# A change to a kernel

A Trainium2 kernel in raw Bass. Each change is traced through the code before it is run; then its result is given, and at the end why.

## The inputs

The reference program's inputs, by name, type and shape:

~~~text
x: float32 [8, 256, 128]
ctx_1024: float32 [8, 512, 128]
g_xattn: float32 [1]
g_ffn: float32 [1]
L0_xattn_ln_gamma: float32 [128]
L0_xattn_ln_beta: float32 [128]
L0_xattn_w_q: float32 [128, 1024]
L0_xattn_w_kv: float32 [128, 2048]
L0_xattn_w_out: float32 [1024, 128]
L0_xattn_b_out: float32 [128]
L0_xattn_gate: float32 [1]
L0_ffn_gate_w: float32 [128, 8]
L0_ffn_w1: float32 [8, 128, 512]
L0_ffn_w2: float32 [8, 512, 128]
~~~

## The kernel

This version passes the check below. Parts that the changes do not touch are left out, as marked.

~~~python
from contextlib import ExitStack
import concourse.bass as bass
from concourse import mybir
F32 = mybir.dt.float32
F32R = mybir.dt.float32r
F16 = mybir.dt.float16
BF16 = mybir.dt.bfloat16
U32 = mybir.dt.uint32
ALU = mybir.AluOpType
ACT = mybir.ActivationFunctionType
AX = mybir.AxisListType
P = 128
def gated_block(nc, x, ctx_1024, g_xattn, g_ffn, ln_gamma, ln_beta, w_q, w_kv, w_out, b_out, gate,
                gate_w, w1, w2, out):
    B, SQ, D = x.shape
    SK = ctx_1024.shape[1]
    INNER = w_q.shape[1]
    DH = 64
    H = INNER // DH
    PAIRS = H // 2
    QT = SQ // P
    KT = SK // P
    TT = B * QT
    E, _, F = w1.shape
    FT = F // P
    CAP = 160
# ... lines 27 to 30 left out
    KQ = SK + SQ
    BQ, BK, AK, AQ = 0, SQ, KQ, KQ + SK
    STW = 2 * KQ
    H_QLO, H_KHI, H_QHI, H_KLO, H_QHI2 = 0, SQ, SQ + SK, 2 * SQ + SK, 2 * KQ
    HLW = 2 * KQ + SQ
    LIFT = 0.875
    AHEAD = 4
    BUFS = AHEAD
# ... lines 39 to 42 left out
    with ExitStack() as ctx:
# ... lines 44 to 61 left out
        cT_hi = sb("cT_hi", [P, SK], F32R)
        cT_lo = sb("cT_lo", [P, SK], F32R)
        HL = sb("HL", [P, 2, HLW], F32R)
        ST = sb("ST", [P, BUFS, 2, STW], F32R)
        VH = sb("VH", [P, KT, H, DH + 2], F16)
# ... lines 67 to 72 left out
        MX = sb("MX", [P, 2, 2, QT], F32)
# ... lines 74 to 76 left out
        O = sb("O", [P, QT, INNER], F32)
        OT = sb("OT", [P, QT * PAIRS, P], F32)
# ... lines 79 to 126 left out
        psM = pb("psM", [P, QT, 512])
# ... lines 128 to 165 left out
        kq_hi_done = sem("kq_hi_done")
        kq_lo_done = sem("kq_lo_done")
        stack_in = [sem(f"stack_in{i}") for i in range(BUFS)]
        smax_psum = sem("smax_psum")
        max_done = sem("max_done")
        mt_psum = sem("mt_psum")
# ... lines 172 to 175 left out
        score_psum = sem("score_psum")
        exp_done = sem("exp_done")
# ... lines 178 to 223 left out
        def is_last(b):
            return isinstance(b, int) and b == B - 1
        def is_first(b):
            return isinstance(b, int) and b == 0
# ... lines 228 to 232 left out
        def stack_value(b, hp):
            return b * (64 * PAIRS // BUFS) + 64 * (hp // BUFS + 1)
        def mrow_value(b, hp):
            return b * (32 * PAIRS // 2) + 32 * (hp // 2 + 1)
        def v_group(b, hp):
            if hp < KT:
                return (b, 1, hp)
            return None if is_last(b) else (b + 1, 0, hp - KT)
        OT_STEPS = {4: (0, 0), 6: (0, 1), 0: (1, 2), 1: (1, 3)}
        def ot_group(b, hp):
            if hp not in OT_STEPS or (is_first(b) and OT_STEPS[hp][0]):
                return (b, 2) if is_last(b) and hp == PAIRS - 1 else None
# ... lines 245 to 247 left out
        def next_pair(b, hp, k):
            return (b, hp + k) if hp + k < PAIRS else (b + 1, hp + k - PAIRS)
        HALF = INNER // 2
        W_PARTS = [(c, half) for half in range(2) for c in (1, 0, 2)]
        def w_cols(part):
            c, half = W_PARTS[part]
            return slice(c * INNER + half * HALF, c * INNER + (half + 1) * HALF)
# ... lines 255 to 263 left out
        def kq_banks(j):
            if j in (1, 3):
                return psS[0][:, 0:SK], psS[1][:, 0:SQ]
            return psKQ[:, 0:SK], psKQ[:, SK:KQ]
        V_BANKS = [psX, psO, psX, psO]
# ... lines 269 to 277 left out
        def _(sp):
            def load_w(part):
                c, half = W_PARTS[part]
                cols = slice(half * HALF, (half + 1) * HALF)
# ... lines 282 to 295 left out
            def stacks(b, hp):
                j = b * PAIRS + hp
                buf, par = hp % BUFS, hp % 2
                sp.wait_ge(kq_lo_done, 2 * j + 2)
                sp.wait_ge(kq_hi_done, 2 * j + 2)
                if not (is_first(b) and hp < BUFS):
                    sp.wait_ge(score_psum, 4 * j - 4 * (BUFS - 1))
                for h in range(2):
                    parts = HL[64 * h:64 * h + 64, par, :].bitcast(F32)
                    both = bass.AP(parts.tensor, parts.offset, [parts.ap[0], [SQ, 2], [1, KQ]])
                    sp.dma_start(ST[0:64, buf, h, :].bitcast(F32).rearrange("p (g n) -> p g n", g=2), both)\
                      .then_inc(stack_in[buf], 16)
                    sp.dma_start(ST[64:128, buf, h, AK:STW].bitcast(F32), parts[:, H_KLO:H_KLO + KQ])\
                      .then_inc(stack_in[buf], 16)
            def max_rows(b, hp):
                j = b * PAIRS + hp
                buf, par = hp % BUFS, hp % 2
                sp.wait_ge(mrow_done, j + 1)
                for qt in range(QT):
                    dst = ST[64:66, buf, :, BQ + P * qt:BQ + P * qt + P].bitcast(F32)
                    sp.dma_start(dst, MROW[4 * qt:4 * qt + 4, par, :].bitcast(F32))\
                      .then_inc(mrow_in[par], 16)
            def x1_store(b):
                sp.wait_ge(x1_done, B - 1 + QT if is_last(b) else b + 1)
                sp.dma_start(out_b[b], x_now).then_inc(x1_out, 16)
            for hp in range(AHEAD - 1):
# ... lines 322 to 324 left out
            stacks(0, AHEAD - 1)
# ... lines 326 to 328 left out
            def batch(b):
                for j, hp in slots(b):
                    if hp == 0 and not is_last(b):
                        sp.wait_ge(ctxt_psum, b + 1)
                        sp.dma_start(ctx_raw[:], ctx_t[b + 1]).then_inc(ctx_in, 16)
                    if not (is_last(b) and hp + 1 >= PAIRS):
                        max_rows(*next_pair(b, hp, 1))
                    if not (is_last(b) and hp + AHEAD >= PAIRS):
                        stacks(*next_pair(b, hp, AHEAD))
# ... lines 338 to 342 left out
                    if is_last(b) and hp >= PAIRS - AHEAD:
                        if hp == PAIRS - AHEAD:
                            sp.wait_ge(kq_psum, B * PAIRS)
                        for e in (2 * (hp + AHEAD - PAIRS), 2 * (hp + AHEAD - PAIRS) + 1):
# ... lines 347 to 350 left out
            for i in range(3):
                tiles = slice(4 * i, min(4 * i + 4, ST_TILES))
# ... lines 353 to 356 left out
        def _(pool):
# ... lines 358 to 363 left out
            pool.memset(ST[:].bitcast(F32)[64:128, :, :, BQ:BK], LIFT).then_inc(stack_consts, 1)
# ... lines 365 to 368 left out
            pool.memset(ST[:].bitcast(F32)[64:128, :, :, BK:AK], 1.0).then_inc(stack_consts, 1)
# ... lines 370 to 396 left out
            for i in range(2):
                half_rows = slice(i * SLOTS // 2, (i + 1) * SLOTS // 2)
# ... lines 399 to 420 left out
                        pool.tensor_tensor(PLO[:, par, h, :], P32[:, h, :], PHI[:, par, h, :],
                                           ALU.subtract).then_inc(plo_done, 1)
                    if is_first(b) and hp >= BIAS_STEP:
                        pool.wait_ge(bo_scaled, 1)
                        for i in range(4 * (hp - BIAS_STEP), 4 * (hp - BIAS_STEP) + 4, 2):
                            pool.tensor_tensor(X1[:, i:i + 2, :], X1[:, i:i + 2, :],
                                               bo[:].unsqueeze(1).to_broadcast([P, 2, D]), ALU.add).then_inc(x_biased, 1)
                    if hp == MOMENTS_STEP and not is_first(b):
                        token_rstd(b - 1)
                    if hp == RANKS_STEP and not is_first(b):
                        scatter(b - 1)
            each_batch(pool, batch)
            token_rstd(B - 1)
            scatter(B - 1)
            pool.wait_ge(x1_out, 16 * B)
            pool.wait_ge(target_done, 2)
            for t in range(ST_TILES):
                pool.wait_ge(final_done, t + 1)
                pool.indirect_dma_start(out=out_rows, out_offset=bass.IndirectOffsetOnAxis(target[:, t:t + 1], 0),
                                        in_=yrows[:, t, :], in_offset=None, bounds_check=TT * P - 1,
                                        oob_is_err=False).then_inc(out_done, 16)
        @block.scalar
        def _(act):
            def split_w(part):
                cs = w_cols(part)
                act.wait_ge(w_in[part], 16)
                act.activation(w_hi[:, cs], wraw[:, cs], ACT.Copy).then_inc(w_hi_done, 1)
            def xt_hi(i):
                t0, t1 = XCHUNKS[i]
                act.wait_ge(xt_psum, i + 1)
                if i == 0:
                    act.wait_ge(small_in, 32)
                if i:
                    act.wait_ge(xt_lo_done, i)
                act.activation(x_stage(i), x_bank(i)[:, 0:P * (t1 - t0)], ACT.Identity, bias=beta[:, 0:1],
                               scale=gamma[:, 0:1]).then_inc(xt_f32, 1)
                act.wait_ge(xt_f32, i + 1)
                act.activation(xT_hi[:, P * t0:P * t1], x_stage(i), ACT.Copy).then_inc(xt_hi_done, 1)
            def ctxt_hi(b):
                act.wait_ge(ctxt_psum, b + 1)
                act.activation(cT_hi[:], psX[:], ACT.Copy).then_inc(ctxt_hi_done, 1)
            def kq_hi(b, hp):
                j = b * PAIRS + hp
                act.wait_ge(kq_psum, j + 1)
# ... lines 465 to 470 stand in the diff
                    act.activation(HL[:, hp % 2, H_QHI:H_QHI + SQ], q_psum, ACT.Copy).then_inc(kq_hi_done, 1)
                else:
                    act.activation(HL[:, hp % 2, H_KHI:H_KHI + KQ], psKQ[:, 0:KQ], ACT.Copy).then_inc(kq_hi_done, 1)
                act.activation(HL[:, hp % 2, H_QHI2:H_QHI2 + SQ], q_psum, ACT.Copy).then_inc(kq_hi_done, 1)
            def max_row(b, hp):
                j = b * PAIRS + hp
                act.wait_ge(mt_psum, j + 1)
                if not (is_first(b) and hp < 2):
                    act.wait_ge(mrow_in[hp % 2], mrow_value(*back(b, hp, 2)))
                act.activation(MROW[:, hp % 2, :], psKQ[0:4 * QT, KQ:KQ + P], ACT.Copy).then_inc(mrow_done, 1)
            def v_hi(b, half, kt, bank=psX):
                n = b * 2 * KT + half * KT + kt
                act.wait_ge(v_psum, n + 1)
                act.activation(VH[:, kt, 8 * half:8 * half + 8, 0:DH],
                               bank[:].rearrange("p (h d) -> p h d", d=DH), ACT.Copy).then_inc(v_hi_done, 1)
            def tokt_copy(b, bank=psX):
                act.wait_ge(tokt_psum, b + 1)
                act.activation(tT[:], bank[:, 0:QT * P], ACT.Copy).then_inc(tokt_done, 1)
            def router_exp(b):
                act.wait_ge(route, b * ROUTE + 2)
                act.activation(lexp[:], cand[:], ACT.Exp).then_inc(lexp_done, 1)
            def ot_copy(b, i, bank=psX):
                act.wait_ge(ot_psum, b * 4 + i + 1)
                if i < 2 and not is_first(b):
                    act.wait_ge(proj_psum, b)
                act.activation(OT[:, 4 * i:4 * i + 4, :], bank[:].rearrange("p (t c) -> p t c", c=P),
                               ACT.Copy).then_inc(ot_done, 1)
            def exps(j, c, first_pairs):
                h = c // 2
                act.wait_ge(score_psum, 4 * j + c + 1)
                if not (first_pairs):
                    act.wait_ge(plo_done, 2 * j - 2 + h + 1)
                act.activation(P32[:, h, 512 * (c % 2):512 * (c % 2) + 512], psS[c % 2][:], ACT.Exp,
                               scale=SCALE).then_inc(exp_done, 1)
            split_w(0)
            ctxt_hi(0)
            xt_hi(0)
            split_w(1)
            split_w(2)
            for hp in range(AHEAD):
                kq_hi(0, hp)
                v_hi(0, 0, hp, V_BANKS[hp])
                if hp == 1:
                    for part in range(3, 6):
# ... lines 515 to 520 left out
            def batch(b):
                for j, hp in slots(b):
# ... lines 523 to 525 left out
                    if not (is_last(b) and hp + 1 >= PAIRS):
                        max_row(*next_pair(b, hp, 1))
                    if not (is_last(b) and hp + AHEAD >= PAIRS):
                        kq_hi(*next_pair(b, hp, AHEAD))
# ... lines 530 to 545 left out
                    if hp == CTX_STEP and not is_last(b):
# ... lines 547 to 559 left out
            for e in range(E):
                if e == LATE_ROWS:
                    rows_in(2)
                for i in range(2):
# ... lines 564 to 566 left out
                    act.activation(hT[:, e % 2, 2 * i:2 * i + 2, :],
                                   psM[:, i, 0:2 * CAP].rearrange("p (f c) -> p f c", f=2), ACT.Relu).then_inc(h_done, 1)
        @block.vector
        def _(dve):
            stats_count = [0]
            def moments(t0, t1):
                n = stats_count[0]
                for t in range(t0, t1):
                    dve.bn_stats(stats[:, t, :], X1[:, t, :]).then_inc(stats_done, 1)
                for t in range(t0, t1):
                    dve.wait_ge(stats_done, n + t - t0 + 1)
                    dve.bn_aggr(mv[:, t, :], stats[:, t, :]).then_inc(mv_done, 1)
                dve.wait_ge(mv_done, n + t1 - t0)
                stats_count[0] = n + t1 - t0
            def both_variances(t0, t1):
                dve.tensor_scalar(vv[:, t0:t1], mv[:, t0:t1, 1], 1.0 + EPS, EPS * EPS, ALU.mult, ALU.add)\
                   .then_inc(vv_done, 1)
            def split_w(part):
                cs = w_cols(part)
                dve.wait_ge(w_hi_done, part + 1)
                dve.tensor_tensor(w_lo[:, cs], wraw[:, cs], w_hi[:, cs].bitcast(F32), ALU.subtract).then_inc(w_lo_done, 1)
            def xn(i):
                if i >= 2:
                    dve.wait_ge(rstd_done, 3)
                for t in range(*XCHUNKS[i]):
                    dve.tensor_scalar(OT[:, t, :], X1[:, t, :], mv[:, t, 0:1], rstd[:, t:t + 1], ALU.subtract,
                                      ALU.mult).then_inc(xn_done, 1)
            def xt_lo(i):
                t0, t1 = XCHUNKS[i]
                dve.wait_ge(xt_hi_done, i + 1)
                dve.tensor_tensor(xT_lo[:, P * t0:P * t1], x_stage(i), xT_hi[:, P * t0:P * t1].bitcast(F32),
                                  ALU.subtract).then_inc(xt_lo_done, 1)
            def ctxt_lo(b):
                dve.wait_ge(ctxt_hi_done, b + 1)
                dve.tensor_tensor(cT_lo[:], psX[:], cT_hi[:].bitcast(F32), ALU.subtract).then_inc(ctxt_lo_done, 1)
            def kq_lo(b, hp):
                j = b * PAIRS + hp
                dve.wait_ge(kq_hi_done, 2 * j + 2)
                hl = HL[:, hp % 2, :]
                k_psum, q_psum = kq_banks(j) if is_first(b) else kq_banks(0)
                dve.tensor_tensor(hl[:, H_KLO:H_KLO + SK], k_psum,
                                  hl[:, H_KHI:H_KHI + SK].bitcast(F32), ALU.subtract).then_inc(kq_lo_done, 1)
                dve.tensor_tensor(hl[:, H_QLO:H_QLO + SQ], q_psum,
                                  hl[:, H_QHI:H_QHI + SQ].bitcast(F32), ALU.subtract).then_inc(kq_lo_done, 1)
            def v_lo(b, half, kt, bank=psX):
                n = b * 2 * KT + half * KT + kt
# ... lines 613 to 629 stand in the diff
                                         op1=ALU.subtract).then_inc(mxs_lo_done, 1)
            def normalise_heads(b, hp, start_of_all):
                j = b * PAIRS + hp
                sums = psO[:, 0:2 * QT * (DH + 1)].rearrange("p (g d) -> p g d", d=DH + 1)
                dve.wait_ge(pv_done, 2 * j + 2)
                dve.reciprocal(rden[:, hp % 2, :], sums[:, :, DH]).then_inc(rden_done, 1)
                dve.wait_ge(rden_done, j + 1)
                if hp % 2 == 0 and not is_first(b):
                    dve.wait_ge(ot_psum, b * 4 - 4 + hp // 2 + 1)
                if start_of_all:
                    dve.wait_ge(scattered, 32)
                o = O[:, :, P * hp:P * hp + P].rearrange("p q (h d) -> p h q d", h=2)
                dve.tensor_tensor(o, sums[:, :, 0:DH].rearrange("p (h q) d -> p h q d", h=2),
                                  rden[:, hp % 2, :].rearrange("p (h q) -> p h q", h=2).unsqueeze(3)
                                  .to_broadcast([P, 2, QT, DH]), ALU.mult).then_inc(norm_done, 1)
            def add_attention(b, banks=None):
                dve.wait_ge(proj_psum, b + 1)
                dve.wait_ge(x_biased, TT // 2)
                dve.wait_ge(scattered, 32 + b * 16 * QT)
                if banks:
                    for q, bank in enumerate(banks):
                        dve.scalar_tensor_tensor(out=x_now[:, q, :], in0=bank[:, 0:D], scalar=gscale[:, 0:1],
                                                 in1=X1[:, b * QT + q, :], op0=ALU.mult, op1=ALU.add).then_inc(x1_done, 1)
                    return
                dve.scalar_tensor_tensor(out=x_now, in0=psX[:, 0:QT * D].rearrange("p (q d) -> p q d", q=QT),
                                         scalar=gscale[:, 0:1], in1=X1[:, bass.ds(b * QT, QT), :], op0=ALU.mult,
                                         op1=ALU.add).then_inc(x1_done, 1)
            def token_moments(b):
                dve.wait_ge(x1_done, B - 1 + QT if is_last(b) else b + 1)
                dve.tensor_copy(mark[:], gscale[:])
                for q in range(QT):
                    dve.bn_stats(stats[:, q, :], x_now[:, q, :]).then_inc(stats_done, 1)
                dve.wait_ge(stats_done, TT + b * QT + QT)
                dve.tensor_copy(mark[:], gscale[:])
                for q in range(QT):
                    dve.bn_aggr(mv[:, q, :], stats[:, q, :]).then_inc(mv_done, 1)
                dve.wait_ge(mv_done, TT + b * QT + QT)
                dve.tensor_scalar(vv[:, 0:QT], mv[:, 0:QT, 1], EPS, None, ALU.add).then_inc(vv_done, 1)
            def tokens(b):
                dve.wait_ge(rstd_done, 3 + b + 1)
                for q in range(QT):
                    dve.tensor_scalar(tok[:, q, :], x_now[:, q, :], mv[:, q, 0:1], rstd[:, q:q + 1], ALU.subtract,
                                      ALU.mult).then_inc(tok_done, 1)
            def wide(a):
                return a.unsqueeze(2).to_broadcast([P, QT, E])
            def choose(b):
# ... lines 676 to 678 left out
                dve.tensor_reduce(lmax[:], lg, AX.X, ALU.max).then_inc(route, 1)
# ... lines 680 to 682 left out
                dve.scalar_tensor_tensor(out=winners[:], in0=cand[:], scalar=0.0, in1=iota_e[:], op0=ALU.is_equal,
                                         op1=ALU.mult).then_inc(route, 1)
                dve.wait_ge(route, n + 3)
                dve.tensor_reduce(first[:], winners[:], AX.X, ALU.min).then_inc(route, 1)
                dve.wait_ge(route, n + 4)
                dve.tensor_tensor(hot, iota_e[:], wide(first[:]), ALU.is_equal).then_inc(route, 1)
            def place(b):
                n = b * ROUTE
                ranks = ps_ranks.rearrange("p (t e) -> p t e", e=E)
                dve.wait_ge(pos_psum, b + 1)
                dve.tensor_tensor(rank[:], ranks[:, 0:QT, :], taken[:].unsqueeze(1).to_broadcast([P, QT, E]), ALU.add)\
                   .then_inc(route, 1)
                dve.wait_ge(route, n + 6)
                dve.tensor_tensor(taken[:], ranks[:, QT, :], taken[:], ALU.add).then_inc(route, 1)
                dve.tensor_tensor(rank_hot[:], rank[:], hot, ALU.mult).then_inc(route, 1)
                dve.wait_ge(lexp_done, b + 1)
                dve.tensor_reduce(lsum[:], lexp[:], AX.X, ALU.add).then_inc(route, 1)
                dve.wait_ge(route, n + 8)
                dve.tensor_reduce(pos[:], rank_hot[:], AX.X, ALU.add).then_inc(route, 1)
                dve.tensor_scalar(slotf[:], first[:], float(CAP), float(E * CAP - 1), ALU.mult, ALU.add).then_inc(route, 1)
                dve.wait_ge(route, n + 9)
                dve.reciprocal(prob1[:], lsum[:]).then_inc(route, 1)
                dve.wait_ge(route, n + 11)
                dve.tensor_scalar(over[:], pos[:], float(CAP), DROPPED, ALU.is_gt, ALU.mult).then_inc(route, 1)
                dve.tensor_tensor(pos[:], slotf[:], pos[:], ALU.add).then_inc(route, 1)
                dve.wait_ge(route, n + 12)
                dve.tensor_scalar(row[:, :, R_PROB], prob1[:], tgates[:, 2:3], None, ALU.mult).then_inc(route, 1)
                dve.tensor_copy(row[:, :, R_ID], ids[:, bass.ds(b * QT, QT)]).then_inc(route, 1)
                dve.wait_ge(route, n + 16)
                dve.tensor_tensor(slot_now[:], pos[:], over[:], ALU.add).then_inc(slot_done, 1)
            dve.wait_ge(x_in, 16)
            moments(0, QT)
            both_variances(0, QT)
            split_w(0)
            dve.wait_ge(rstd_done, 1)
            xn(0)
            ctxt_lo(0)
            xt_lo(0)
            split_w(1)
            split_w(2)
            for hp in range(2):
                kq_lo(0, hp)
                v_lo(0, 0, hp, V_BANKS[hp])
            dve.wait_ge(x_rest_in, 16)
# ... lines 727 to 743 stand in the diff
            dve.wait_ge(ident_zero, 4)
# ... lines 745 to 757 stand in the diff
                        xt_lo(X_STEPS[hp])
                    if is_first(b) and 0 <= hp < 3:
                        xn(hp + 2)
                    if hp == PROJECT_STEP and not is_first(b):
                        add_attention(b - 1)
                    if hp == CTX_STEP:
                        v_lo(*v_group(b, hp))
                    if hp == LOGITS_STEP and not is_first(b):
                        dve.wait_ge(logit_psum, b)
                    if hp == RANKS_STEP and not is_first(b):
                        dve.wait_ge(pos_psum, b)
                    if not (is_first(b) and hp == 0):
                        normalise_heads(*back(b, hp, 1), is_first(b) and hp == 1)
                    if hp == LOGITS_STEP and not is_first(b):
# ... lines 772 to 780 stand in the diff
                        ctxt_lo(b + 1)
                    if is_first(b) and hp == BIAS_STEP - 1:
                        dve.wait_ge(bo_in, 16)
                        dve.tensor_scalar(bo[:], bo[:], gscale[:, 0:1], None, ALU.mult).then_inc(bo_scaled, 1)
                    if hp == MOMENTS_STEP and not is_first(b):
                        token_moments(b - 1)
                    if hp == TOK_STEP and not is_first(b):
                        tokens(b - 1)
            each_batch(dve, batch)
            normalise_heads(B - 1, PAIRS - 1, False)
            add_attention(B - 1, [psX, psM[:, 0]])
            token_moments(B - 1)
            tokens(B - 1)
            choose(B - 1)
            place(B - 1)
            for i in range(3):
                dve.wait_ge(xe_in[i], 16)
            dve.tensor_scalar(empty[:], xe[:, :, R_ID], 0.0, DROPPED, ALU.is_equal, ALU.mult).then_inc(target_done, 1)
            dve.wait_ge(target_done, 1)
            dve.scalar_tensor_tensor(out=target[:], in0=xe[:, :, R_ID], scalar=-1.0, in1=empty[:], op0=ALU.add,
                                     op1=ALU.add).then_inc(target_done, 1)
            def y_rows(i):
                dve.wait_ge(yrow_psum, i + 1)
                for n in range(2):
                    t = 2 * i + n
                    dve.scalar_tensor_tensor(out=yrows[:, t, :], in0=psS[i % 2][:, P * n:P * n + P],
                                             scalar=xe[:, t, R_PROB:R_PROB + 1], in1=xe[:, t, R_X:R_X + D],
                                             op0=ALU.mult, op1=ALU.add).then_inc(final_done, 1)
            for e in range(E):
                dve.wait_ge(y_psum, e + 1)
                dve.tensor_copy(yT[:, e * CAP:(e + 1) * CAP], [psO, psX][e % 2][:, 0:CAP]).then_inc(y_done, 1)
                for i in range(OUT_GROUPS):
                    if ROWS_AFTER[i] == e:
                        y_rows(i)
        @block.tensor
        def _(pe):
            def matmul3(dst, hi_l, lo_l, hi_r, lo_r):
                pe.matmul(dst, hi_l, hi_r, start=True, stop=False)
                pe.matmul(dst, hi_l, lo_r, start=False, stop=False)
                return pe.matmul(dst, lo_l, hi_r, start=False, stop=True)
            x_free = [None]
            def wait_x(free_when):
                if x_free[0]:
                    pe.wait_ge(*x_free[0])
                x_free[0] = free_when
            def ctx_transposes(b):
                pe.wait_ge(ctx_in, 16 * b + 16)
                wait_x((ctxt_lo_done, b + 1))
                for kt in range(KT):
                    last = pe.transpose(psX[:, P * kt:P * kt + P], ctx_raw[:, kt, :], ident[:])
                last.then_inc(ctxt_psum, 1)
            def k_project(b, hp):
                j = b * PAIRS + hp
                if not (is_first(b) and hp < 2):
                    pe.wait_ge(kq_lo_done, 2 * j - 2 if is_first(b) and hp < AHEAD else 2 * j)
                if hp == 0:
                    pe.wait_ge(ctxt_lo_done, b + 1)
                k_cols = slice(INNER + P * hp, INNER + P * hp + P)
                k_psum, _ = kq_banks(j) if is_first(b) else kq_banks(0)
                matmul3(k_psum, w_hi[:, k_cols], w_lo[:, k_cols], cT_hi[:], cT_lo[:])
            def q_project(b, hp):
                if not (is_first(b) and hp < AHEAD):
                    pe.wait_ge(mrow_done, b * PAIRS + hp - AHEAD + 2)
                q_cols = slice(P * hp, P * hp + P)
                xs = bass.ds(b * SQ, SQ)
                if not is_first(b) and hp == 0:
                    pe.wait_ge(xt_lo_done, len(XCHUNKS) if not isinstance(b, int) or b > 1 else 2)
                _, q_psum = kq_banks(b * PAIRS + hp) if is_first(b) else kq_banks(0)
                matmul3(q_psum, w_hi[:, q_cols], w_lo[:, q_cols], xT_hi[:, xs], xT_lo[:, xs])\
                    .then_inc(kq_psum, 1)
            def v_project(b, half, kt, bank=psX):
                if bank is psX:
                    wait_x((v_lo_done, b * 2 * KT + half * KT + kt + 1))
                pe.wait_ge(ctxt_lo_done, b + 1)
# ... lines 855 to 870 stand in the diff
                pe.wait_ge(mxs_lo_done, j + 1)
                pe.wait_ge(kq_lo_done, 2 * kq_before)
                maxima = MXS[:, hp % 2].bitcast(F32).rearrange("p q r h -> p (q r h)")
                pe.transpose(psKQ[0:4 * QT, KQ:KQ + P], maxima, ident[:]).then_inc(mt_psum, 1)
            def scores(b, hp, c):
                j = b * PAIRS + hp
                buf, h = hp % BUFS, c // 2
                if c == 0:
                    pe.wait_ge(mrow_in[hp % 2], mrow_value(b, hp))
                if not (is_first(b) and hp == 0 and c < 2):
                    pe.wait_ge(exp_done, 4 * j + c - 1)
                for i in range(2):
                    kt = 2 * (c % 2) + i
                    dst = psS[c % 2][:, SQ * i:SQ * i + SQ]
                    pe.matmul(dst, ST[:, buf, h, AK + P * kt:AK + P * kt + P], ST[:, buf, h, AQ:STW], start=True, stop=False)
                    last = pe.matmul(dst, ST[:, buf, h, BK + P * kt:BK + P * kt + P], ST[:, buf, h, BQ:BK],
                                     start=False, stop=True)
                last.then_inc(score_psum, 1)
            def values(b, hp, h):
                j = b * PAIRS + hp
                par, head = hp % 2, 2 * hp + h
                pe.wait_ge(plo_done, 2 * j + h + 1)
                if h == 0:
                    if not (is_first(b) and hp == 0):
                        pe.wait_ge(norm_done, j)
                    if hp % 4 == 0:
                        pe.wait_ge(v_lo_done, b * 2 * KT + KT * (hp // 4 + 1))
                for qt in range(QT):
                    g = (h * QT + qt) * (DH + 1)
                    for kt in range(KT):
                        cs = slice(SQ * kt + P * qt, SQ * kt + P * qt + P)
                        phi, plo = PHI[:, par, h, cs], PLO[:, par, h, cs]
                        first_, last_ = kt == 0, kt == KT - 1
                        pe.matmul(psO[:, g:g + DH + 1], phi, VH[:, kt, head, 0:DH + 1], start=first_, stop=False)
                        pe.matmul(psO[:, g:g + DH], phi, VL[:, kt, head, :], start=False, stop=False)
                        last = pe.matmul(psO[:, g:g + DH + 1], plo, VH[:, kt, head, 0:DH + 1], start=False,
                                         stop=last_)
                last.then_inc(pv_done, 1)
            def o_transposes(b, i, bank=psX):
                if bank is psX:
                    wait_x((ot_done, b * 4 + i + 1))
                pe.wait_ge(norm_done, b * PAIRS + 2 * i + 2)
                for n in range(4):
                    pair, qt = divmod(4 * i + n, QT)
                    last = pe.transpose(bank[:, P * n:P * n + P], O[:, qt, P * pair:P * pair + P], ident[:])
                last.then_inc(ot_psum, 1)
            def tok_transposes(b, bank=psX):
                if bank is psX:
                    wait_x((tokt_done, b + 1))
                pe.wait_ge(tok_done, b * QT + QT)
                for q in range(QT):
                    last = pe.transpose(bank[:, P * q:P * q + P], tok[:, q, :], ident[:])
                last.then_inc(tokt_psum, 1)
            def logits(b):
                pe.wait_ge(tokt_done, b + 1)
                pe.wait_ge(exp_w_in, 16 + 16 * E)
                for q in range(QT):
                    last = pe.matmul(ps_logits[:, E * q:E * q + E], tT[:, P * q:P * q + P], gw[:], start=True, stop=True)
                last.then_inc(logit_psum, 1)
            def ranks(b):
                pe.wait_ge(route, b * ROUTE + 5)
                for i, (counts, c) in enumerate(((tri, 2), (ones_bf, 1), (ones_bf, 0))):
                    last = pe.matmul(ps_ranks, counts[:], hot_padded[:, c:c + QT + 1, :].rearrange("p t e -> p (t e)"),
                                     start=(i == 0), stop=(i == 2))
                last.then_inc(pos_psum, 1)
            def project_last(b, pairs):
                if not pairs[0]:
                    pe.wait_ge(*x_free[0])
                pe.wait_ge(ot_done, b * 4 + (pairs[-1] + 1) // 2)
                for qt in range(QT):
                    dst = [psX, psM[:, 0]][qt][:, 0:D]
                    for pair in pairs:
                        last = pe.matmul(dst, OT[:, pair * QT + qt, :], wo[:, pair, :], start=(pair == 0),
                                         stop=(pair == PAIRS - 1))
                if pairs[-1] == PAIRS - 1:
                    last.then_inc(proj_psum, 1)
            def project(b):
                wait_x((x1_done, b + 1))
                pe.wait_ge(ot_done, b * 4 + 4)
                pe.wait_ge(wo_in, 16)
                for qt in range(QT):
                    dst = psX[:, D * qt:D * qt + D]
                    for pair in range(PAIRS):
                        last = pe.matmul(dst, OT[:, pair * QT + qt, :], wo[:, pair, :], start=(pair == 0),
                                         stop=(pair == PAIRS - 1))
                last.then_inc(proj_psum, 1)
            pe.wait_ge(ident_ready, 1)
            def x_transposes(i):
                if i:
                    wait_x((xt_f32, i + 1))
                t0, t1 = XCHUNKS[i]
                for t in range(t0, t1):
                    if t in POOL_TILES:
                        pe.wait_ge(xn_rest_done, POOL_TILES.index(t) + 1)
                    else:
                        pe.wait_ge(xn_done, DVE_TILES.index(t) + 1)
                    last = pe.transpose(x_bank(i)[:, P * (t - t0):P * (t - t0) + P], OT[:, t, :], ident[:])
                last.then_inc(xt_psum, 1)
            ctx_transposes(0)
            x_transposes(0)
            pe.wait_ge(w_lo_done, 1)
            k_project(0, 0)
            pe.wait_ge(xt_lo_done, 1)
            pe.wait_ge(w_lo_done, 2)
            q_project(0, 0)
            k_project(0, 1)
            q_project(0, 1)
            pe.wait_ge(w_lo_done, 3)
# ... lines 979 to 997 stand in the diff
                if not is_first(b):
# ... lines 999 to 1005 stand in the diff
                    scores(b, hp, 1)
                    if older:
                        values(*back(b, hp, 1), 0)
                    if more1:
# ... lines 1010 to 1017 stand in the diff
                        o_transposes(*ot_group(b, hp))
                    if is_first(b) and hp in X_STEPS:
                        x_transposes(X_STEPS[hp])
                    if hp == PROJECT_STEP and not is_first(b):
                        project(b - 1)
                    if hp == TOKT_STEP and not is_first(b):
                        tok_transposes(b - 1)
                    if hp == CTX_STEP:
                        v_project(*v_group(b, hp))
                    scores(b, hp, 2)
                    if older:
                        values(*back(b, hp, 1), 1)
                    if hp == LOGITS_STEP and not is_first(b):
                        logits(b - 1)
# ... lines 1032 to 1039 stand in the diff
                        ctx_transposes(b + 1)
                    if hp == LOGITS_STEP and not is_first(b):
                        pe.wait_ge(route, b * ROUTE - ROUTE + 2)
                    if hp == RANKS_STEP and not is_first(b):
                        pe.wait_ge(route, b * ROUTE - ROUTE + 7)
                if is_last(b):
                    project_last(b, range(PAIRS - 2))
                    values(b, PAIRS - 1, 0)
                    values(b, PAIRS - 1, 1)
                    o_transposes(b, 3, psS[0])
                    project_last(b, range(PAIRS - 2, PAIRS))
                    tok_transposes(b, psS[1])
                    logits(b)
                    ranks(b)
            each_batch(pe, batch)
            pe.wait_ge(w2_in, 16 * E)
            def rows_in(i):
                pe.wait_ge(xe_in[i], 16)
                if i == 2:
                    pe.wait_ge(xet_done, 1)
                for n in range(min(4, ST_TILES - 4 * i)):
                    last = pe.transpose(psS[i % 2][:, P * n:P * n + P], xe[:, 4 * i + n, 0:D], ident[:])
                last.then_inc(xet_psum, 1)
            def rows_out(i):
                pe.wait_ge(y_done, ROWS_AFTER[i] + 1)
                pe.wait_ge(xet_done, 3)
                if i >= 2:
                    pe.wait_ge(final_done, 2 * (i - 1))
                for n in range(2):
                    s = 2 * i + n
                    last = pe.transpose(psS[i % 2][:, P * n:P * n + P], yT[:, P * s:P * s + P], ident[:])
                last.then_inc(yrow_psum, 1)
            def up(e):
                for i in range(2):
                    if e:
                        pe.wait_ge(h_done, 2 * e - 1 + i)
                    for f in (2 * i, 2 * i + 1):
                        last = pe.matmul(psM[:, i, (f % 2) * CAP:(f % 2) * CAP + CAP], w1s[:, e, P * f:P * f + P],
                                         xeT[:, e * CAP:(e + 1) * CAP], start=True, stop=True)
                    last.then_inc(h_psum, 1)
            def down(e):
                pe.wait_ge(h_done, 2 * e + 2)
                if e >= 2:
                    pe.wait_ge(y_done, e - 1)
                for f in range(FT):
                    last = pe.matmul([psO, psX][e % 2][:, 0:CAP], w2s[:, e, f, :], hT[:, e % 2, f, :],
                                     start=(f == 0), stop=(f == FT - 1))
                last.then_inc(y_psum, 1)
# ... lines 1088 to 1127 left out
~~~

## The check

Each version is built for the chip and then run in the instruction-level simulator with its race detector on. The run must end, and the outputs must be finite and agree with the reference within bounds. A version can fail by a data race, a semaphore race, a deadlock, NaN or inf, wrong values, a read of memory that it has not written, or a refusal by the build. The simulator fills memory that was never written with NaN and refuses most reads of bytes that still belong to an earlier tile.

## Change 1, to the kernel above

~~~diff
--- before.py
+++ after.py
@@ -465,6 +465,7 @@
                 if not (is_first(b) and hp < 2):
                     pb_, php = back(b, hp, 2)
                     act.wait_ge(stack_in[php % BUFS], stack_value(pb_, php))
+                    act.wait_ge(smax_psum, 2 * j - 2)
                 k_psum, q_psum = kq_banks(j) if is_first(b) else kq_banks(0)
                 if is_first(b) and hp in (1, 3):
                     act.activation(HL[:, hp % 2, H_KHI:H_KHI + SK], k_psum, ACT.Copy)
@@ -613,17 +614,17 @@
                 dve.wait_ge(v_hi_done, n + 1)
                 dve.tensor_tensor(VL[:, kt, 8 * half:8 * half + 8, :], bank[:].rearrange("p (h d) -> p h d", d=DH),
                                   VH[:, kt, 8 * half:8 * half + 8, 0:DH], ALU.subtract).then_inc(v_lo_done, 1)
-            def row_max(b, hp, h):
-                j = b * PAIRS + hp
-                dve.wait_ge(smax_psum, 2 * j + h + 1)
-                if not (is_first(b) and hp < 2):
-                    dve.wait_ge(mt_psum, j - 1)
-                dve.tensor_reduce(MX[:, hp % 2, h, :], psM[:], AX.X, ALU.max).then_inc(max_done, 1)
+            def row_max(b, hp, qt):
+                j = b * PAIRS + hp
+                dve.wait_ge(smax_psum, 2 * j + qt + 1)
+                dve.tensor_reduce(MX[:, hp % 2, :, qt], psM[:], AX.X, ALU.max).then_inc(max_done, 1)
             def split_max(b, hp):
                 j = b * PAIRS + hp
                 maxima = MX[:, hp % 2].rearrange("p h q -> p q h")
                 hi, lo = MXS[:, hp % 2, :, 0, :], MXS[:, hp % 2, :, 1, :]
                 dve.wait_ge(max_done, 2 * j + 2)
+                if not (is_first(b) and hp < 2):
+                    dve.wait_ge(mt_psum, j - 1)
                 dve.tensor_scalar(hi, maxima, -1.0, None, ALU.mult).then_inc(mxs_hi_done, 1)
                 dve.wait_ge(mxs_hi_done, j + 1)
                 dve.scalar_tensor_tensor(out=lo, in0=maxima, scalar=-1.0, in1=hi.bitcast(F32), op0=ALU.mult,
@@ -727,17 +728,20 @@
             moments(*XCHUNKS[1])
             both_variances(*XCHUNKS[1])
             row_max(0, 0, 0)
-            kq_lo(0, 2)
             row_max(0, 0, 1)
             split_max(0, 0)
+            kq_lo(0, 2)
             v_lo(0, 0, 2, V_BANKS[2])
-            kq_lo(0, 3)
-            v_lo(0, 0, 3, V_BANKS[3])
             row_max(0, 1, 0)
             moments(XCHUNKS[1][1], TT)
             both_variances(XCHUNKS[1][1], TT)
             row_max(0, 1, 1)
             split_max(0, 1)
+            kq_lo(0, 3)
+            v_lo(0, 0, 3, V_BANKS[3])
+            row_max(0, 2, 0)
+            row_max(0, 2, 1)
+            split_max(0, 2)
             dve.wait_ge(tgate_done, 1)
             dve.tensor_tensor(gscale[:], tgates[:, 0:1], tgates[:, 1:2], ALU.mult).then_inc(gscale_done, 1)
             dve.wait_ge(gscale_done, 1)
@@ -745,13 +749,13 @@
             dve.wait_ge(w_lo_rest_done, 3)
             def batch(b):
                 for j, hp in slots(b):
-                    more2 = not (is_last(b) and hp + 2 >= PAIRS)
+                    more3 = not (is_last(b) and hp + 3 >= PAIRS)
                     dve.wait_ge(exp_done, 4 * j + 2)
                     if not (is_first(b) and hp < 2):
                         dve.wait_ge(pv_done, 2 * j - 3)
                     dve.tensor_copy(PHI[:, hp % 2, 0, :], P32[:, 0, :]).then_inc(phi0_done, 1)
-                    if more2:
-                        row_max(*next_pair(b, hp, 2), 0)
+                    if more3:
+                        row_max(*next_pair(b, hp, 3), 0)
                     if not (is_last(b) and hp + AHEAD >= PAIRS):
                         kq_lo(*next_pair(b, hp, AHEAD))
                     if is_first(b) and hp in X_STEPS:
@@ -772,9 +776,9 @@
                         choose(b - 1)
                     if hp == RANKS_STEP and not is_first(b):
                         place(b - 1)
-                    if more2:
-                        row_max(*next_pair(b, hp, 2), 1)
-                        split_max(*next_pair(b, hp, 2))
+                    if more3:
+                        row_max(*next_pair(b, hp, 3), 1)
+                        split_max(*next_pair(b, hp, 3))
                     if v_group(b, hp) and hp != CTX_STEP:
                         v_lo(*v_group(b, hp))
                     if hp == CTX_STEP and not is_last(b):
@@ -855,16 +859,17 @@
                 cs = slice(P * kt, P * kt + P)
                 ws = slice(2 * INNER + 512 * half, 2 * INNER + 512 * half + 512)
                 matmul3(bank[:], cT_hi[:, cs], cT_lo[:, cs], w_hi[:, ws], w_lo[:, ws]).then_inc(v_psum, 1)
-            def max_scores(b, hp, h):
-                j = b * PAIRS + hp
-                buf = hp % BUFS
-                if h == 0:
-                    pe.wait_ge(stack_in[buf], stack_value(b, hp))
-                if not (is_first(b) and hp == 0 and h == 0):
-                    pe.wait_ge(max_done, 2 * j + h)
-                for qt in range(QT):
-                    last = pe.matmul(psM[:, qt, :], ST[:, buf, h, AQ + P * qt:AQ + P * qt + P],
-                                     ST[:, buf, h, AK:AQ], start=True, stop=True)
+            def max_scores(b, hp, qt):
+                j = b * PAIRS + hp
+                hl = HL[:, hp % 2, :]
+                if qt == 0:
+                    pe.wait_ge(kq_hi_done, 2 * j + 2)
+                if not (is_first(b) and hp == 0 and qt == 0):
+                    pe.wait_ge(max_done, 2 * j + qt)
+                for h in range(2):
+                    rows = slice(64 * h, 64 * h + 64)
+                    last = pe.matmul(psM[:, h, :], hl[rows, H_QHI + P * qt:H_QHI + P * qt + P],
+                                     hl[rows, H_KHI:H_KHI + SK], start=True, stop=True)
                 last.then_inc(smax_psum, 1)
             def max_transpose(b, hp, kq_before):
                 j = b * PAIRS + hp
@@ -979,19 +984,21 @@
             v_project(0, 0, 0)
             pe.wait_ge(xt_f32, 1)
             v_project(0, 0, 1, psO)
+            max_scores(0, 0, 0)
             k_project(0, 2)
             q_project(0, 2)
+            max_scores(0, 0, 1)
             v_project(0, 0, 2)
             pe.wait_ge(stack_consts, 3)
-            max_scores(0, 0, 0)
+            max_transpose(0, 0, AHEAD - 1)
+            max_scores(0, 1, 0)
+            max_scores(0, 1, 1)
             k_project(0, 3)
             q_project(0, 3)
             pe.wait_ge(v_lo_done, 2)
             v_project(0, 0, 3, psO)
-            max_scores(0, 0, 1)
-            max_transpose(0, 0, AHEAD - 1)
-            max_scores(0, 1, 0)
-            max_scores(0, 1, 1)
+            max_scores(0, 2, 0)
+            max_scores(0, 2, 1)
             pe.wait_ge(kq_lo_done, 2 * AHEAD)
             pe.wait_ge(w_lo_rest_done, 3)
             def batch(b):
@@ -999,7 +1006,7 @@
                     x_free[0] = (v_lo_done, b * 2 * KT + KT)
                 for j, hp in slots(b):
                     more1 = not (is_last(b) and hp + 1 >= PAIRS)
-                    more2 = not (is_last(b) and hp + 2 >= PAIRS)
+                    more3 = not (is_last(b) and hp + 3 >= PAIRS)
                     ahead = not (is_last(b) and hp + AHEAD >= PAIRS)
                     older = not (is_first(b) and hp == 0)
                     scores(b, hp, 0)
@@ -1010,8 +1017,8 @@
                         max_transpose(*next_pair(b, hp, 1), j + AHEAD if ahead else B * PAIRS)
                     if ahead:
                         k_project(*next_pair(b, hp, AHEAD))
-                    if more2:
-                        max_scores(*next_pair(b, hp, 2), 0)
+                    if more3:
+                        max_scores(*next_pair(b, hp, 3), 0)
                     if ahead:
                         q_project(*next_pair(b, hp, AHEAD))
                     if ot_group(b, hp):
@@ -1032,8 +1039,8 @@
                     if hp == RANKS_STEP and not is_first(b):
                         ranks(b - 1)
                     scores(b, hp, 3)
-                    if more2:
-                        max_scores(*next_pair(b, hp, 2), 1)
+                    if more3:
+                        max_scores(*next_pair(b, hp, 3), 1)
                     if v_group(b, hp) and hp != CTX_STEP:
                         v_project(*v_group(b, hp))
                     if hp == CTX_STEP and not is_last(b):
~~~

### Trace

1. The diff in order.
 - ACT `kq_hi`: adds `act.wait_ge(smax_psum, 2 * j - 2)`.
 - DVE `row_max`: third index becomes `qt`, output `MX[:, par, :, qt]`; the `mt_psum` wait moves to `split_max`.
 - DVE prologue: reordered, pair 2 row maxima added. DVE loop: `more3`, pair j+3.
 - PE `max_scores`: reads `HL` instead of `ST`, writes `psM[:, h, :]`, waits `kq_hi_done` in place of `stack_in`.
 - PE prologue reordered; PE loop uses `more3`.

2. Shapes and meaning. `scores` reaches kt = 3, so KT = 4 and SK = 512; QT = 2, SQ = 256, KQ = 768. `V` groups and `OT_STEPS` fit PAIRS = 8. `psM` is [P, 2, 512] fp32, two banks; index h is 0 or 1, one bank each. Each matmul writes 512 columns. The reduce yields [P, 2] into `MX[:, par, :, qt]`, also two elements, and `split_max` reads h and q by name. Old maxima came from QHI·(KHI+KLO), new ones from QHI·KHI. The shift is applied to every key of a query alike, so softmax cancels it, and only a tiny rise in the exponent follows. Values hold.

3. Are the new operands legal? For h = 0 both use partitions 0-63, for h = 1 both use 64-127, start 64. These are different row tiles, which the PSUM page of the Trainium skill forbids in one bank at a time. Here h = 0 always writes bank 0 and h = 1 always bank 1, and the next qt first waits on `max_done`. No shared bank.

4. Is `HL` overwritten while PE reads it? kq_hi(j) reuses the parity of j-2. max_scores(j-2) raises `smax_psum` to 2(j-2)+2 = 2j-2, exactly the added wait. Pair 2 waits 2, pair 3 waits 4, pair 31 waits 60. `kq_lo` writes only QLO and KLO, which the new matmuls do not read. For pairs 1 and 3 the K copy has no increment, but the two later ACT copies on the strict FIFO raise the count to 2j+2. Closed.

5. Prologue cycle? PE: max_scores(0,0,0) needs kq_hi_done 2. k_project(0,2) needs kq_lo_done 2. max_scores(0,0,1) needs max_done 1, from the first DVE row_max. ACT kq_hi(0,2) needs smax 2 and stack_in[0] 64, both available. DVE split_max(0,0), then kq_lo(0,2), makes kq_lo_done 6, as max_transpose(0,0,3) requires. max_scores(0,1,1) needs max_done 3, after v_lo(0,0,2), whose v_project precedes it. ACT kq_hi(0,3) needs smax 4, from max_scores(0,1,1), which precedes q_project(0,3). max_scores(0,2,1) needs max_done 5, after kq_lo(0,3) and v_lo(0,0,3), both fed by earlier PE work. split_max(0,2) needs mt_psum 1, met. The left-out ACT lines 515-520 cannot be traced; the printed chain has no cycle.

6. Loop cycle? Step j: max_scores(j+3,0) needs kq_hi_done 2j+8, from ACT step j-1, and max_done 2j+6, from DVE step j-1. max_scores(j+3,1) needs 2j+7, from row_max(j+3,0), gated by exp_done 4j+2 and pv_done 2j-3, both earlier on PE. split_max(j+3) needs mt_psum j+2, which max_transpose(j+1) in step j supplies. kq_hi(j+4) needs smax 2j+6, complete after step j-1. No cycle.

7. `MX` without the old `mt_psum` wait: can row_max(j) overwrite what split_max(j-2) still reads? PE issues max_transpose(j-2) before max_scores(j,0): in the loop at step j-3, in the prologue (0,0) ahead of (0,2). It waits `mxs_lo_done` j-1. So smax_psum 2j+1 carries that completion to DVE. `MXS` keeps its explicit wait in `split_max`. Closed.

8. What else did the removed `pe.wait_ge(stack_in[buf], stack_value(b, hp))` protect? `scores` reads `ST[:, buf, h, AK...]`, `AQ:STW` and `BK`, `BQ` columns, filled by the four `stacks` DMAs. Its own waits are `mrow_in` and `exp_done`. Is there another road from stack_in(j) to scores(j)? kq_hi(j+2) waits stack_in of pair j, and max_scores(j+2,0) waits kq_hi_done 2(j+2)+2. PE issues that before scores(j): scores(0) follows max_scores(0,2), scores(1) follows step 0's max_scores(0,3). A middle pair 5 of the first batch is covered by pair 7's max_scores at hp = 4. That road holds while pair j+2 exists.

9. Last batch, B-1. `more3` is false from hp = 5; the final max_scores is pair 7 at hp = 4. kq_hi(B-1,7) waited the stack of pair 5. `kq_hi` is no longer called from hp = 4 on. So who waits stack_in[2] for pair 6 and stack_in[3] for pair 7? The printed waits on `stack_in` are now only those in `kq_hi`, and none names these pairs.

10. Test the `mrow_in` road for pair 6. scores(6,0) waits mrow_in[0] ← SP max_rows(6) ← mrow_done ← mt_psum ← mxs_lo_done ← max_done ← smax_psum ← kq_hi_done. Formerly stack_in joined at smax_psum; now nothing there knows that the stack DMA landed. SP issues stacks(6) at hp = 2 and max_rows(6) at hp = 5, both from SP. The DMA page of the Trainium skill states that completion is not FIFO per issuing engine and that a reader needs the earlier DMA's own completion semaphore. The row DMA touches two partitions and may use fewer engines than the 64-partition stack copies, so its count proves nothing for them.

11. Other roads: max_transpose waits kq_lo_done, a producer of the DMA source, not its end. exp_done and score_psum concern earlier pairs. SP lines 338-342 and 347-350 are left out and cannot be judged; no printed line adds the missing wait. Pair 7 has the same gap: stacks(7) at hp = 3, scores(7) at hp = 7.

12. Weighing. The `HL` reuse, `MX`/`MXS` reuse, banks and counts all close. What remains is PE reading `ST` for pairs 6 and 7 of the last batch with no order after the DMAs writing it. By timing the data would usually have landed, so values may be right, but the accesses are unordered on every schedule. The forecast is a data race on `ST` in the tail, with some doubt over how the detector treats two DMAs of one queue and over the left-out SP lines.

Verdict before the run: it fails with a data race (chance of passing: 27 in 100).

### Result

The version failed with a data race.

~~~text
RaceCondition: Single-core race (core 0)
READ(ST) without proper synchronization with prior op WRITE(ST) that updates stack_in2 to 976, but this READ only waited on stack_in2 >= 960. The prior op is SDMA packets on HWDGE queue of SP (qSPDynamicHW) engines 0,1,2,3,4,5,6,7,8,9,10,11,12,13,14,15 (#406 on engine 0).
Prior Instruction I-404 :  SP DMACopy wait:S[score_psum]>=236 out=[dt.float32@ST_set+6144:[[12288, 64], [768, 2], [1, 768]]] in=[dt.float32@HL_set:[[3584, 64], [256, 2], [1, 768]]] queue=qSPDynamicHW mode=Copy oob_is_err=True cce_op=AluOpType.bypass single_packet=False ant_dge_precooked=False  update:S[stack_in2]+=16
Current Instruction I-5445 :  PE Matmult wait:S[exp_done]>=247 out=[dt.float32@psS0_set:[[512, 128], [1, 256]]] in=[dt.float32r@ST_set+7424:[[12288, 128], [1, 256]], dt.float32r@ST_set+6912:[[12288, 128], [1, 128]]] start_tensor_calc=True stop_tensor_calc=False tile_size=(128, 128) tile_position=(0, 0) 
~~~

## Trying a fix

Steps 9 and 10 found it. `score_psum>=236` and `exp_done>=247` give j = 62, pair 6 of the last batch: `stack_in2` was covered only to 960, while its first DMA raises it to 976. `scores` must itself wait for 1024; pair 7 needs the same, so the wait belongs there.

~~~diff
--- before.py
+++ after.py
@@ -882,4 +882,5 @@
                 buf, h = hp % BUFS, c // 2
                 if c == 0:
+                    pe.wait_ge(stack_in[buf], stack_value(b, hp))
                     pe.wait_ge(mrow_in[hp % 2], mrow_value(b, hp))
                 if not (is_first(b) and hp == 0 and c < 2):
~~~

The wait covers all four stack DMAs of every pair, 6 and 7 of the last batch included. SP issues them before that pair's row DMAs, so no cycle arises. The next increments of the same semaphore follow `score_psum` of this pair, hence the new wait. What remains is a second fault hidden in the tail or in left-out lines that relied on the old ordering; a pass is likely. Chance of passing: 87 in 100.

The patched version passed the check.

The pass confirms that the `stack_in` wait in `scores` removes the reported race and that no second fault stood behind it in the check. The patched version was not run on a chip. The patch cures the fault for both pair 6 and pair 7; for pairs with a later pair j+2 it repeats an order already there. It gives up no part of the change: `max_scores` still reads `HL`. The printed code shows no other place to mend.

## Why change 1 failed

Before the change, PE had passed `pe.wait_ge(stack_in[buf], stack_value(b, hp))` in `max_scores`, and that wait also protected the later `ST` reads in `scores`. The deciding rule comes from the Trainium skill's DMA page: only the full completion count shows landed data, and a queue's completions are not FIFO. A chip could therefore read stale `ST`; how often was not measured.

The trace in hindsight. The forecast of a data race on `ST` in the tail was right. Steps 8, 9 and 10 decided it, and they hold. The result settles the doubt of step 12 for these two DMAs of one queue: the checker does not take the later row DMA, which touches only two partitions, as proof of the earlier stack copy, which runs on 16 engines. It also shows that the left-out SP lines named in step 11 add no order for pair 6. The gap for pair 7 was not reported, as the run stopped first; the patched version closes it with the same line.

To carry over. When an early reader of a DMA-filled buffer moves to another source, check whether its removed semaphore wait also covered later readers on that engine. Test the last pairs of the last batch, where waits made on behalf of a following pair no longer run.
